# Conditioned RMS norm, GEGLU up-projection, and quantized down-projection with residual addition

A Trainium2 kernel in Tile, and a series of changes to it. Each change is traced through the code, then its result is given.

The kernel normalizes tokens, scales them by a vector made from `cond`, multiplies them by `up_w` in blocks of 128 gate rows and 128 value rows, applies a gated GELU, and then multiplies the rounded result by a ternary form of `down_w` before adding the residual. Each weight block is scaled by a power of two (`iv`), combined into sums for a seven-product scheme, split (block and sums) into high and low F16 parts and spilled to `s_dram` for later batches. For the first batch, `first_batch` prepares blocks a few steps ahead while `plain_half` multiplies the current one. The mean absolute value of `down_w` comes from eight parts staged in `R[:, 1]`, summed one by one by `d_sum` into the columns of `wsum` and reduced by `d_total`. The schedule is manual, so each engine takes its instructions in the order of the code, and waits follow from the reads and writes of tiles.

## The inputs

The reference program's inputs, by name, type and shape:

~~~text
x: float32 [4, 1024, 512]
cond_256: float32 [4, 128]
L0_cond_norm_w: float32 [512, 128]
L0_cond_up_w: float32 [4096, 512]
L0_cond_down_w: float32 [512, 2048]
~~~

## The kernel

This version passes the check below. Parts that the changes do not touch are left out, as marked.

~~~python
from contextlib import ExitStack
from itertools import islice, zip_longest
import concourse.bass as bass
import concourse.tile as tile
from concourse import bass_isa, mybir
from concourse.masks import make_identity
from concourse._compat import with_exitstack
F32 = mybir.dt.float32
F16 = mybir.dt.float16
BF16 = mybir.dt.bfloat16
F8 = mybir.dt.float8e4
I32 = mybir.dt.int32
AF = mybir.ActivationFunctionType
ALU = mybir.AluOpType
AX = mybir.AxisListType
PSUM = bass.MemoryType.PSUM
P = 128
EXPONENT = 0x7F800000
MAGIC = 1.5 * 2.0**23
EPS = 1e-6
W_UP = 2.0**12
X_UP = 2.0**8
C_ALL = 7
PLACE = {4: 0, 5: 1, 6: 2, 2: 3, 3: 4, 0: 5, 1: 6}
Y_FROM, Y_TO = 3, 5
W_AT = {
# ... lines 27 to 39 left out
):
    nc = tc.nc
    PE, ACT, DVE, POOL, SP = nc.tensor, nc.scalar, nc.vector, nc.gpsimd, nc.sync
    B, S, D = x.shape
    C = cond.shape[1]
    FF = down_w.shape[1]
    TOK = 512
    HALF = D // 2
    NA = TOK // P
    NK = D // P
    NJ = FF // P
# ... lines 51 to 53 left out
    cpool = ctx.enter_context(tc.tile_pool(name="const", bufs=1))
    sm = ctx.enter_context(tc.tile_pool(name="small", bufs=2))
    wpool = ctx.enter_context(tc.tile_pool(name="work", bufs=2))
    psum = ctx.enter_context(tc.tile_pool(name="psum", bufs=2, space=PSUM))
    ident = cpool.tile([P, P], F32, name="ident")
    neghalf = cpool.tile([P, 4], F32, name="neghalf")
    DVE.memset(neghalf, -0.5)
    emask = cpool.tile([P, 2], I32, name="emask")
    DVE.memset(emask, EXPONENT)
    undo = cpool.tile([P, 4], F32, name="undo")
    DVE.memset(undo[:, :2], 1.0 / W_UP)
    DVE.memset(undo[:, 2:], 0.5 / W_UP)
    undo_up, undo_sum = undo[:, :2], undo[:, 2:]
    unmagic = cpool.tile([P, 1], F32, name="unmagic")
    DVE.memset(unmagic, -MAGIC)
    one = cpool.tile([P, 1], F32, name="one")
    DVE.memset(one, 1.0)
    ones = one.to_broadcast([P, P])
    R = cpool.tile([P, 2, NA * 2048], F32, name="R")
    M_AT = NA * C_ALL * HALF
    NSLOT = NJ + 2
    H = cpool.tile([P, NSLOT, 2, TOK], F32, name="H")
    wd = cpool.tile([P, 2, 4, NJ // 2, P], BF16, name="wd")
    wd8 = wd.bitcast(F8).rearrange("p c k j (o y) -> p c k j o y", y=2)
    SXY = cpool.tile([P, 2, 7, 2, HALF], F16, name="SXY")
    s_dram = tc.dram_tile([NJ, P, 7 * 2 * HALF], F16, name="s_dram")
    col, row = H[:, 8, 0, :32], H[:, 8, 0, 32:64]
    DVE.memset(col[:, 0:1], 0.0)
# ... lines 82 to 85 left out
    for n in range(0, P, 32):
        c = slice(n, n + 32)
        DVE.tensor_tensor(ident[c, c], row[c], col[c], ALU.is_equal)
    warm = H[:, 9, 0].bitcast(F16)[:, :TOK]
    DVE.memset(warm, 0.0)
    am_dram = tc.dram_tile([B, 2 * TOK], F32, name="am_dram")
    rows_dram = tc.dram_tile([NK * B, P], F32, name="rows_dram")
    def t_view(b):
        v = R[:, b % 2].bitcast(F16)[:, : NA * C_ALL * 2 * HALF]
        return v.rearrange("p (a c l k t) -> p a c l k t", a=NA, c=C_ALL, l=2, k=2)
    def q_view(b):
        v = R[:, b % 2].bitcast(BF16)
        return v.rearrange("p (a h j t) -> p a h j t", a=NA, h=2, j=NJ)
    def m_view(b, h):
        return R[:, b % 2, M_AT + TOK * h : M_AT + TOK * (h + 1)]
    XP = R[:, 0, 0:4096].bitcast(F16)
    XP = XP.rearrange("p (l k t) -> p l k t", l=2, k=NK)
    S_more = R[:, 0, 4096 : 4096 + 7 * HALF].bitcast(F16).rearrange(
        "p (c w f) -> p c w f", c=7, w=2
    )
    A21 = R[:, 0, 6144 : 6144 + 768].bitcast(F16).rearrange("p (n w f) -> p n w f", n=3, w=2)
    FAST = NJ - 2
    T0 = wd.bitcast(F16).rearrange("p a b c d -> p (a b c d)")
    T0 = T0.rearrange("p (c l k t) -> p c l k t", c=4, l=2, k=2)
    def s_tile(g):
        if g >= NJ:
            return SXY[:, (g + 1) % 2]
        return S_more if g % 3 == 2 else SXY[:, g % 3]
    def h_slots(g, n=1):
        s = g % NSLOT
        return H[:, s : s + n]
    def pow2_floor(t):
        ti = t.bitcast(I32)
        m = emask[: t.shape[0], : t.shape[-1]]
        DVE.tensor_tensor(ti, ti, m, ALU.bitwise_and)
    def bank(tag, bufs, shape=None, name=None):
        return psum.tile(shape or [P, TOK], F32, name=name or tag, tag=tag, bufs=bufs)
    def po_bank(name, shape=None):
        return bank("po", 3, shape, name)
    scT = cpool.tile([P, NK, B], F32, name="scT")
    dx = cpool.tile([P, B], F32, name="dx")
    ux = cpool.tile([P, B], F32, name="ux")
# ... lines 128 to 151 left out
    def cond_first_row():
        pc = bank("B", 1, name="pc")
        PE.matmul(pc[:, :C], ones[:1, :], cn[:1], start=True, stop=True)
        return pc
    def cond_scale(b, rows):
        for k in range(NK):
            DVE.scalar_tensor_tensor(
                dots, nw[:, k], 1.0, rows[:, :C], ALU.mult, ALU.mult, accum_out=scT[:, k, b : b + 1]
            )
    def cond_largest(b0, b1):
# ... lines 162 to 164 left out
        mx = sm.tile([P, B], F32, name=f"mx_{b0}", tag="mx")[:, : b1 - b0]
        DVE.tensor_reduce(
            mx, v.rearrange("p k b -> p b k"), AX.X, ALU.max, apply_absolute_value=True
        )
        return mx
    def cond_over(mx, b0, b1, tag):
        pm = bank(tag, {"po": 3}.get(tag, 2), [B, P], f"pm_{b0}")[: b1 - b0]
        PE.transpose(pm, mx, ident)
        return pm
    def cond_range_steps(pm, b0, b1):
        n = b1 - b0
        dg = sm.tile([B, B], F32, name=f"dg_{b0}", tag="dg")[:n, :n]
        yield dg
        d4 = sm.tile([B, 1], F32, name=f"d4_{b0}", tag="d4")[:n]
        DVE.tensor_reduce(d4, pm, AX.X, ALU.max)
        yield
        DVE.tensor_scalar(d4, d4, 1e-30, None, ALU.max)
        yield
        pow2_floor(d4)
        yield
        DVE.tensor_scalar(dg, ident[:n, :n], d4, 1.0 / X_UP, ALU.mult, ALU.mult)
    def cond_range(pm, b0, b1):
        steps = cond_range_steps(pm, b0, b1)
        dg = next(steps)
        in_turn(steps)
        return dg
    def cond_spread(dg, b0, b1, tag):
        n = b1 - b0
        pd = bank(tag, {"po": 3}.get(tag, 2), [P, B], f"pd_{b0}")[:, :n]
        PE.matmul(pd, ones[:n, :], dg, start=True, stop=True)
        return pd
    def cond_undo(pd, b0, b1):
        DVE.reciprocal(ux[:, b0:b1], pd)
        if b0 == 0:
            DVE.tensor_scalar(scT[:, :, 0], scT[:, :, 0], ux[:, 0:1], None, ALU.mult)
        DVE.tensor_copy(dx[:, b0:b1], pd)
    def cond_rows():
        pr = po_bank("pr", [NK * B, P])
        PE.transpose(pr, scT.rearrange("p k b -> p (k b)"), ident)
        rows = sm.tile([NK * B, P], F32, name="rows", bufs=1)
        DVE.tensor_copy(rows, pr)
        SP.dma_start(out=rows_dram, in_=rows)
    def cond_load_scale(b):
        sc = wpool.tile([P, D], F32, name=f"sc_{b}", tag="sc", bufs=1)
        SP.dma_start(
            out=sc.rearrange("p (k q) -> p k q", k=NK),
            in_=rows_dram.rearrange("(k b) q -> b k q", b=B)[b].partition_broadcast(P),
        )
        return sc
    def cond_bring(b, sc):
        DVE.tensor_scalar(sc, sc, ux[:, b : b + 1], None, ALU.mult)
    sw = cpool.tile([P, NJ, 2], F32, name="sw")
    sg0 = sm.tile([P, NJ, 2], F32, name="sg_0", tag="sg")
    up_v = up_w.rearrange("(t j p) d -> j p t d", t=2, p=P)
    W_SLOT = {1: 12, 2: 13, 0: 14}
    W_EARLY = {3: 11, 4: 6, 5: 7, 6: 9, 7: 10, 8: 11}
    ROW_SLOT = {2: 16, 3: 8, 4: 15, 5: 16}
    iv = {}
    pw = {}
    def wn(j):
        return H[:, W_EARLY.get(j, W_SLOT[j % 3])]
    sf = H[:, 17].rearrange("p t (n f) -> p (t n) f", n=2)
    def w_load(j, ts=(1, 0)):
        if j > 2:
            SP.dma_start(out=wn(j), in_=up_v[j])
            return
        for t in ts:
            SP.dma_start(out=wn(j)[:, t], in_=up_v[j][:, t])
    BY_SUM = 3
    def row_place(j):
        return H[:, ROW_SLOT.get(j, 15 + j % 2)]
    def w_largest(j, t0=0, t1=2):
        t = slice(t0, t1)
        am = sm.tile([P, 2], F32, name=f"wam_{j}_{t0}", tag="wam")[:, t]
        if j >= BY_SUM:
            for n in range(2):
                jk = row_place(j).bitcast(F16)[:, n, :D]
                ACT.activation(jk, wn(j)[:, n], AF.Abs, accum_out=am[:, n : n + 1])
            return am
        DVE.tensor_reduce(am, wn(j)[:, t], AX.X, ALU.max, apply_absolute_value=True)
        return am
    def w_factor_steps(j, am, t0=0, t1=2):
        t = slice(t0, t1)
        pow2_floor(am)
        yield
        DVE.scalar_tensor_tensor(
            sw[:, j, t], am, 2.0**-100, (undo_sum if j >= BY_SUM else undo_up)[:, t], ALU.max, ALU.mult
        )
        yield
        if j not in iv:
            iv[j] = sm.tile([P, 2], F32, name=f"iv_{j}", tag="iv", bufs=3)
        DVE.reciprocal(iv[j][:, t], sw[:, j, t])
    def in_turn(*steps):
        for _ in zip_longest(*steps):
            pass
    def w_factor(j, am, t0=0, t1=2):
        in_turn(w_factor_steps(j, am, t0, t1))
    def w_range(j, t0=0, t1=2):
        w_factor(j, w_largest(j, t0, t1), t0, t1)
    def w_gain(j):
        if j < 3:
            DVE.tensor_tensor(sg0[:, j, :], sw[:, j, :], dx[:, 0:1].to_broadcast([P, 2]), ALU.mult)
        elif j % 2 == 0 or j == NJ - 1:
            c = slice(j - 1, j + 1)
            DVE.tensor_scalar(sg0[:, c], sw[:, c], dx[:, 0:1], None, ALU.mult)
    ROWS = 2
    LATE = 6
    def w_scale(j, ts=(1, 0), eng=None):
        eng = eng or (ACT if j >= ROWS else POOL)
        for t in ts:
            w, r = wn(j)[:, t], iv[j][:, t : t + 1]
            if eng is ACT:
                ACT.activation(w, w, AF.Copy, scale=r)
            else:
                eng.tensor_scalar(w, w, r, 1.0, ALU.mult, ALU.mult)
    def w_turn(j, banks=None, ts=(1, 0)):
        if j not in pw:
            pw[j] = banks or [po_bank(f"pw_{j}_{t}") for t in (1, 0)]
        for t in ts:
            n = 1 - t
            for k in range(NK):
                PE.transpose(
                    pw[j][n][:, k * P : (k + 1) * P], wn(j)[:, t, k * P : (k + 1) * P], ident
                )
    def a_parts(j):
        s = s_tile(j)
        return s[:, 5:7], s[:, 3] if j >= ROWS else A21[:, j % 3], s[:, 4]
    def w_rows(j):
        v = row_place(j).bitcast(F16).rearrange("p t d -> p (t d)")
        n = v.rearrange("p (n w f) -> p n w f", n=4, w=2)
        f = wn(j).rearrange("p t (n f) -> p (t n) f", n=2)
        c = slice(int(j >= FAST), 4)
        ACT.copy(n[:, c, 0], f[:, c])
        DVE.tensor_tensor(n[:, c, 1], f[:, c], n[:, c, 0], ALU.subtract)
        SP.dma_start_transpose(
            s_tile(j)[:, 3 + c.start : 7].rearrange("p n w (k f) -> p (n w k) f", k=2),
            n[:, c].rearrange("p n w f -> p (n w f)"),
        )
    def w_high(j, ts=(1, 0)):
        gate, a21, a22 = a_parts(j)
        g, v = (p.rearrange("p (n f) -> p n f", n=2) for p in pw[j])
        if 1 in ts:
            ACT.copy(gate[:, :, 0], g)
        if 0 in ts:
            ACT.copy(a21[:, 0], v[:, 0])
            ACT.copy(a22[:, 0], v[:, 1])
    def w_low(j, ts=(1, 0)):
        gate, a21, a22 = a_parts(j)
        g, v = (p.rearrange("p (n f) -> p n f", n=2) for p in pw[j])
        if 1 in ts:
            DVE.tensor_tensor(gate[:, :, 1], g, gate[:, :, 0], ALU.subtract)
        if 0 in ts:
            DVE.tensor_tensor(a21[:, 1], v[:, 0], a21[:, 0], ALU.subtract)
            DVE.tensor_tensor(a22[:, 1], v[:, 1], a22[:, 0], ALU.subtract)
    def s_sums(j, eng=POOL):
        v = wn(j).rearrange("p t (n f) -> p t n f", n=2)
        a11, a12, a21, a22 = v[:, 1, 0], v[:, 1, 1], v[:, 0, 0], v[:, 0, 1]
        eng.tensor_tensor(sf[:, 0], a21, a22, ALU.add)
        eng.tensor_tensor(sf[:, 2], a11, a21, ALU.subtract)
        eng.tensor_tensor(sf[:, 1], sf[:, 0], a11, ALU.subtract)
        eng.tensor_tensor(sf[:, 3], a12, sf[:, 1], ALU.subtract)
    s_rows = {}
    def s_parts(j):
        if j >= FAST:
            if j not in s_rows:
                s_rows[j] = [
                    wpool.tile([P, 2, 2, HALF], F16, name=f"s_rows_{j}_{n}", tag="xr") for n in range(2)
                ]
            return [(s_rows[j][n], sf[:, 2 * n : 2 * n + 2]) for n in range(2)]
        s = s_tile(j)
        s4 = A21[:, j % 3 : j % 3 + 1] if j >= ROWS else s[:, 3:4]
        return (s[:, 0:3], sf[:, 0:3]), (s4, sf[:, 3:4])
    def s_high(j):
        for s, f in s_parts(j):
            ACT.copy(s[:, :, 0], f)
    def s_low(j, eng):
        for s, f in s_parts(j):
            eng.tensor_tensor(s[:, :, 1], f, s[:, :, 0], ALU.subtract)
    def s_spill(j):
        def out(c0, c1, v):
            SP.dma_start(
                out=s_dram[j, :, c0 * 2 * HALF : c1 * 2 * HALF],
                in_=v.rearrange("p c w f -> p (c w f)"),
            )
# ... lines 349 to 360 left out
    def s_turn(j):
        for n in range(2):
            SP.dma_start_transpose(
                s_tile(j)[:, 2 * n : 2 * n + 2].rearrange("p c w (k f) -> p (c w k) f", k=2),
                s_rows[j][n].rearrange("p c w f -> p (c w f)"),
            )
    def s_load(g, c0, c1, turn=False):
        s, d = s_tile(g)[:, c0:c1], s_dram[g % NJ, :, c0 * 2 * HALF : c1 * 2 * HALF]
        if turn:
            SP.dma_start_transpose(s.rearrange("p c w (k f) -> p (c w k) f", k=2), d)
        else:
            SP.dma_start(out=s.rearrange("p c w f -> p (c w f)"), in_=d)
    def s_load_x(g, between=()):
        s_load(g, Y_TO, C_ALL)
        for f in between:
            f()
        s_load(g, 0, Y_FROM, True)
    def s_load_y(g):
        s_load(g, Y_FROM + 1, Y_TO)
        s_load(g, Y_FROM, Y_FROM + 1, True)
    wmean = cpool.tile([P, 1], F32, name="wmean")
    wsc = cpool.tile([P, 1], F32, name="wsc")
    wsum = cpool.tile([P, 2 * NK], F32, name="wsum")
    HF = FF // 2
    ND = 2 * NK
    def d_part(n):
        return R[:, 1, n * HF : (n + 1) * HF]
    def d_at(n):
        return n // 4 + 2 * (n % 2), n // 2 % 2, n % 2
    def d_load(n):
        c, u, _ = d_at(n)
        SP.dma_start(out=d_part(n), in_=down_w[c * P : (c + 1) * P, u * HF : (u + 1) * HF])
    def d_sum(n):
        jk = wpool.tile([P, HF], BF16, name=f"djk_{n}", tag="gm", bufs=1)
        ACT.activation(jk, d_part(n), AF.Abs, accum_out=wsum[:, n : n + 1])
    def d_total():
        part = sm.tile([P, 1], F32, name="wpart", bufs=1)
        DVE.tensor_reduce(part, wsum, AX.X, ALU.add)
        return part
    def d_mean(part):
        pm = po_bank("pmean", [P, 1])
        PE.matmul(pm, ones, part, start=True, stop=True)
        DVE.tensor_scalar(wmean, pm, 1.0 / (D * FF), 1e-5, ALU.mult, ALU.max)
        DVE.reciprocal(wsc, wmean)
    dn = {}
    tn = {}
    def d_fetch(n):
        if n == 2:
            v = H[:, NJ].rearrange("p h t -> p (h t)")
        else:
            tag = ("xn", "xt", None, "nx", "xn", "xt", "nx", "xn")[n]
            v = wpool.tile([P, HF], F32, name=f"dn_{n}", tag=tag, bufs=1)
# ... lines 413 to 415 left out
    def d_round(n):
        ACT.activation(dn[n], dn[n], AF.Copy, scale=wsc, bias=MAGIC)
    def d_sign(n):
        y = n % 2
        if y == 0:
            tn[n // 2] = wpool.tile([P, HF], BF16, name=f"tn_{n}", tag="xr")
        t8 = tn[n // 2].bitcast(F8).rearrange("p (f y) -> p f y", y=2)
        ACT.activation(t8[:, :, y], dn[n], AF.Sign, bias=unmagic, saturate=False)
    def d_turn(m):
        SP.dma_start_transpose(wd[:, m // 2, m % 2], tn[m])
    def w_block(name):
        k, y = W_AT[name]
        return wd8[:, :, k, :, :, y]
    D_SUMS = [("T1", "B12", "B11"), ("T2", "B22", "T1"), ("T3", "B22", "B12"), ("T4", "B21", "T2")]
    def d_sums(ns):
        for n, c in [(n, c) for n in ns for c in range(2)]:
            o, m, l = (w_block(name) for name in D_SUMS[n])
            DVE.tensor_tensor(o[:, c], m[:, c], l[:, c], ALU.subtract, saturate=False)
    def rsqrt(ssq, rs, eng=POOL):
        eng.tensor_scalar(ssq, ssq, 1.0 / D, EPS, ALU.mult, ALU.add)
        POOL.tensor_tensor(rs, ssq, neghalf[:, : rs.shape[-1]], ALU.pow)
    class Tokens:
        def __init__(self, b, a, at=None, nx_at=None):
            self.b, self.a = b, a
            if at is None:
                if b == 1 and a % 2:
                    v = wpool.tile([P, 2 * TOK], F32, name=f"xa_{b}_{a}", tag="am", bufs=1)
                    self.xn = v.rearrange("p (h d) -> p h d", h=2)
                else:
                    self.xn = wpool.tile([P, 2, D], F32, name=f"xn_{b}_{a}", tag="xn", bufs=1)
                self.xt = wpool.tile([P, 4, HALF], F32, name=f"xt_{b}_{a}", tag="xt", bufs=1)
# ... lines 447 to 451 left out
        def load(self):
            SP.dma_start(out=self.xn, in_=xv[self.b, self.a])
        def norm(self):
            b, a = self.b, self.a
            jk = self.xt.rearrange("p (h n) d -> p h (n d)", h=2)
            ssq = sm.tile([P, 2], F32, name=f"ssq_{b}_{a}", tag="ssq")
            self.rs = sm.tile([P, 2], F32, name=f"rs_{b}_{a}", tag="rs")
            for h in range(2):
                ACT.activation(
                    jk[:, h], self.xn[:, h], AF.Square, accum_out=ssq[:, h : h + 1]
                )
            rsqrt(ssq, self.rs)
        def scale(self, sc):
            xn, xt = self.xn, self.xt
            for h in range(2):
                r = self.rs[:, h : h + 1]
                if self.b == 1:
                    DVE.scalar_tensor_tensor(xn[:, h], xn[:, h], r, sc, ALU.mult, ALU.mult)
                else:
                    ACT.activation(xn[:, h], xn[:, h], AF.Copy, scale=r)
                    POOL.tensor_tensor(xn[:, h], xn[:, h], sc, ALU.mult)
            if self.b > 1:
                self.sums()
# ... lines 475 to 489 left out
        def high(self):
            if self.nx_at is None:
                self.nx = wpool.tile(
                    [P, C_ALL, 2, HALF], F16, name=f"nx_{self.b}_{self.a}", tag="nx", bufs=1
                )
            else:
                v = h_slots(self.nx_at, 2).bitcast(F16).rearrange("p s h t -> p (s h t)")
                self.nx = v[:, : C_ALL * 2 * HALF].rearrange(
                    "p (c l d) -> p c l d", c=C_ALL, l=2
# ... lines 499 to 501 left out
        def low(self, eng):
            for n, f in self.parts():
                eng.tensor_tensor(n[:, :, 1], f, n[:, :, 0], ALU.subtract)
        def turn(self):
            SP.dma_start_transpose(
                t_view(self.b)[:, self.a].rearrange("p c l k t -> p (c l k) t"),
                self.nx.rearrange("p c l d -> p (c l d)"),
            )
    TERMS = [(w, 1 - w, k) for w in (1, 0) for k in range(2)] + [(0, 0, k) for k in range(2)]
    FIRST = {0: (0, 0), 1: (2, 0), 2: (2, 1)}
# ... lines 512 to 542 left out
    TMP = [H[:, 5], H[:, 14], H[:, 4], H[:, 12], H[:, 8]]
    def t0_whole(m, k0, h, eng=DVE):
        v = XP[:, :, k0 : k0 + 2, h * TOK : (h + 1) * TOK]
        eng.tensor_tensor(TMP[m], v[:, 0], v[:, 1], ALU.add)
    def t0_sum(o, m, l, op, eng=DVE):
        eng.tensor_tensor(TMP[o], TMP[m], TMP[l], op)
    def t0_high(o, c):
        ACT.copy(T0[:, c, 0], TMP[o])
    def t0_low(o, c, eng=DVE):
        eng.tensor_tensor(T0[:, c, 1], TMP[o], T0[:, c, 0], ALU.subtract)
    sg = {0: sg0}
    def gains(b):
        sg[b] = sm.tile([P, NJ, 2], F32, name=f"sg_{b}", tag="sg")
        DVE.tensor_scalar(sg[b], sw, dx[:, b : b + 1], None, ALU.mult)
    def gain(g, t):
        return sg[g // NJ][:, g % NJ, t : t + 1]
    def h_half(g, h):
        return h_slots(g)[:, 0, h]
    def nothing():
        pass
    WHOLE = 6
    def plain_half(j, h, between=nothing):
        whole = j == WHOLE
        tag = ("po", 3) if whole else ("A", 2) if h or j == 1 else ("B", 1)
        pg = bank(*tag, name=f"pg_{j}_{h}")
        plain(j, 1, h, pg)
        t1 = wpool.tile([P, TOK], F32, name=f"g_{j}_{h}", tag="t1")
        ACT.activation(t1, pg, AF.Gelu, scale=gain(j, 1))
        between()
        pv = bank(*(("po", 3) if whole and not h else ("E", 2)), name=f"pv_{j}_{h}")
        plain(j, 0, h, pv)
        DVE.scalar_tensor_tensor(h_half(j, h), pv, gain(j, 0), t1, ALU.mult, ALU.mult)
    def plain_first(between):
        ps = {1: bank("B", 1, name="pg_0_0"), 0: bank("A", 2, name="pv_0_0")}
# ... lines 577 to 590 left out
        t1 = wpool.tile([P, TOK], F32, name="g_0_0", tag="t1")
        ACT.activation(t1, ps[1], AF.Gelu, scale=gain(0, 1))
        DVE.scalar_tensor_tensor(h_half(0, 0), ps[0], gain(0, 0), t1, ALU.mult, ALU.mult)
    live = {}
    def slot(
        g, x=nothing, y=nothing, z=nothing, early=nothing, mid=(nothing,) * 3, late=nothing
    ):
        up = g < B * NJ
        prev = live.pop(g - 1, None)
        def first_value():
            product(5, g, cur["A"], False, True)
            cur["t2"] = wpool.tile([P, TOK], F32, name=f"t2_{g}", tag="t2")
            ACT.copy(cur["t2"], cur["A"])
        if up:
# ... lines 605 to 612 left out
            cur["v"] = wpool.tile([P, TOK], F32, name=f"v_{g}", tag="v")
# ... lines 614 to 617 left out
            cur["t1"] = wpool.tile([P, TOK], F32, name=f"t1_{g}", tag="t1")
            ACT.activation(cur["t1"], pb, AF.Gelu, scale=gain(g, 1))
        if prev:
            product(3, g - 1, prev["A"], False, True)
            DVE.scalar_tensor_tensor(
                h_half(g - 1, 0), prev["A"], gain(g - 1, 0), prev["t1"], ALU.mult, ALU.mult
            )
        x()
# ... lines 626 to 639 left out
        if prev:
            DVE.scalar_tensor_tensor(
                h_half(g - 1, 1), prev["v"], gain(g - 1, 0), prev["t2"], ALU.mult, ALU.mult
            )
        late()
        z()
    def pair_max(b, i, h):
        v = h_slots(b * NJ + 2 * i, 2)[:, :, h].rearrange("p j t -> p t j")
        m = m_view(b, h)
        if i == 0:
            return [lambda: DVE.tensor_reduce(m, v, AX.X, ALU.max, apply_absolute_value=True)]
        gm = []
        def largest():
            gm.append(wpool.tile([P, TOK], F32, name=f"gm_{b}_{i}_{h}", tag="gm", bufs=1))
            DVE.tensor_reduce(gm[0], v, AX.X, ALU.max, apply_absolute_value=True)
        return [largest, lambda: DVE.tensor_tensor(m, m, gm[0], ALU.max)]
    ready = sm.tile([P, 1], F32, name="ready", bufs=1)
    DVE.memset(ready, 0.0)
    def get_ready():
        POOL.partition_all_reduce(ready, ready, P, bass_isa.ReduceOp.max)
    def am_tile(b):
        return wpool.tile([P, 2 * TOK], F32, name=f"am_{b}", tag="am", bufs=1)
    def token_max(b, h, am):
        c = slice(h * TOK, (h + 1) * TOK)
        POOL.partition_all_reduce(am[:, c], m_view(b, h), P, bass_isa.ReduceOp.max)
    def token_scale(h, am):
        c = slice(h * TOK, (h + 1) * TOK)
        yield 0.5, lambda: DVE.tensor_scalar(
            am[:, c], am[:, c], 1e-5, 1.0 / 127.0, ALU.max, ALU.mult
        )
        def part(n):
            c = slice(n * P, (n + 1) * P)
            return lambda: DVE.reciprocal(am[:, c], am[:, c])
        for n in range(h * NA, (h + 1) * NA):
            yield 0.9, part(n)
    FOLD = 16
    def token_row(h, am):
        few = sm.tile([P, TOK // FOLD], F32, name=f"few_{h}", tag="few")[:FOLD]
        v = am[0:1, h * TOK : (h + 1) * TOK]
        SP.dma_start(out=few, in_=v.rearrange("o (p n) -> o p n", p=FOLD))
        return few
    def token_fold(h, few):
        row = wpool.tile([P, TOK], F32, name=f"row_{h}", tag="gm", bufs=1)[0:1]
        DVE.tensor_scalar(few, few, 1e-5, 1.0 / 127.0, ALU.max, ALU.mult)
        DVE.reciprocal(few, few)
        SP.dma_start(out=row.rearrange("o (p n) -> o p n", p=FOLD), in_=few)
        return row
    def token_spread(b, h, row, am):
        c = slice(h * TOK, (h + 1) * TOK)
        POOL.partition_broadcast(am[:, c], row, P)
        SP.dma_start(out=am_dram[b : b + 1, c], in_=row)
    def token_turn(b, am, h0=0, h1=2):
        c = slice(h0 * TOK, h1 * TOK)
        SP.dma_start(out=am_dram[b : b + 1, c], in_=am[0:1, c])
    def token_undo(b, dq, h0=0, h1=2):
# ... lines 695 to 697 left out
        def bring():
            DVE.reciprocal(dq[:, n], dq[:, n])
            DVE.tensor_scalar(dq[:, n], dq[:, n], wmean, None, ALU.mult)
        return bring
    def grid_of(b, i, h):
        return h_slots(b * NJ + 2 * i, 2)[:, :, h], q_view(b)[:, :, h, 2 * i : 2 * i + 2]
    def by_tile(v):
        return v.rearrange("p j (a t) -> p a j t", a=NA)
    def quant_scale(b, i, h, s):
        v, _ = grid_of(b, i, h)
        r = s[:, h * TOK : (h + 1) * TOK].rearrange("p (o t) -> p o t", o=1)
        DVE.tensor_tensor(v, v, r.to_broadcast([P, 2, TOK]), ALU.mult)
    def quant_round(b, i, h):
        v, q = grid_of(b, i, h)
        DVE.tensor_scalar(q, by_tile(v), MAGIC, MAGIC, ALU.add, ALU.subtract)
    def quant_up(b, i, h):
        v, _ = grid_of(b, i, h)
        ACT.activation(v, v, AF.Copy, bias=MAGIC)
    def quant_down(b, i, h):
        v, q = grid_of(b, i, h)
        ACT.activation(q, by_tile(v), AF.Copy, bias=-MAGIC)
    def rows_of(b, h, a):
        r = b * S + h * TOK + a * P
        return slice(r, r + P)
    def down_load(b, h, a):
        xr = wpool.tile([P, D], F32, name=f"xr_{b}_{h}_{a}", tag="xr")
        SP.dma_start(out=xr, in_=xf[rows_of(b, h, a), :])
        return xr
# ... lines 726 to 735 left out
    def down_end(b, h, a, po, xr, dq, c=slice(None), eng=SP):
        n = h * NA + a
        DVE.scalar_tensor_tensor(xr, po, dq[:, n : n + 1], xr, ALU.mult, ALU.add)
        eng.dma_start(out=of[rows_of(b, h, a), c], in_=xr)
    class Pair:
        def __init__(self, b, a):
            self.b, self.a = b, a
            self.s = {}
        def part(self, h, u, dt=BF16):
            v = R[:, self.b % 2].bitcast(dt)
            v = v.rearrange("p (a h u n) -> p a h u n", a=NA, h=2, u=2)
            return v[:, self.a, h, u]
        def sum1(self, place):
            self.s[1] = place.bitcast(BF16)
            DVE.tensor_tensor(self.s[1], self.part(1, 0), self.part(1, 1), ALU.add)
        def sums(self, place2=None, place4=None):
            a11, a12, a21 = self.part(0, 0), self.part(0, 1), self.part(1, 0)
            self.s[2] = place2.bitcast(F16) if place2 is not None else self.part(0, 0, F16)
            self.s[4] = place4.bitcast(F16) if place4 is not None else self.part(0, 1, F16)
            DVE.tensor_tensor(a21, a11, a21, ALU.subtract)
            DVE.tensor_tensor(self.s[2], self.s[1], a11, ALU.subtract)
# ... lines 757 to 795 left out
        def onto(self, h, v, c):
            n = h * NA + self.a
            xr = self.xrs[h][:, c]
            DVE.scalar_tensor_tensor(xr, v, self.dq[:, n : n + 1], xr, ALU.mult, ALU.add)
    ctx.enter_context(tc.manual_schedule())
    start_t = sm.tile([P, 1], F32, name="start_t", bufs=1)
    eps = sm.tile([P, 1], F32, name="eps", bufs=1)
# ... lines 803 to 807 left out
    def first_load(n, m=1):
        SP.dma_start(
            out=X0[:, n : n + m],
            in_=xf[n * P : (n + m) * P, :].rearrange("(s p) d -> p s d", p=P),
        )
    ssq0 = sm.tile([P, 8], F32, name="ssq0", bufs=1)
    rs0 = sm.tile([P, 8], F32, name="rs0", bufs=1)
    def first_sum(n, eng=ACT):
        v, j, a = X0[:, n], junk[:, n % 4], ssq0[:, n : n + 1]
        if eng is ACT:
            ACT.activation(j, v, AF.Square, accum_out=a)
        else:
            eng.scalar_tensor_tensor(j, v, 1.0, v, ALU.mult, ALU.mult, accum_out=a)
    def rsqrt_root(n, m):
        z = sm.tile([P, m], F32, name=f"newton_{n}", bufs=1)
        ACT.activation(z, ssq0[:, n : n + m], AF.Sqrt, scale=1.0 / D, bias=eps)
        return z
    def rsqrt_steps(n, m, z):
        t, y = ssq0[:, n : n + m], rs0[:, n : n + m]
        ms = sm.tile([P, m], F32, name=f"mean_sq_{n}", bufs=1)
        DVE.reciprocal(y, z)
        yield
        DVE.tensor_scalar(ms, t, 1.0 / D, EPS, ALU.mult, ALU.add)
        yield
        DVE.tensor_tensor(z, y, y, ALU.mult)
        yield
        DVE.scalar_tensor_tensor(z, z, -0.5, ms, ALU.mult, ALU.mult)
        yield
        DVE.scalar_tensor_tensor(y, z, 1.5, y, ALU.add, ALU.mult)
    def first_scale(n, eng):
        r = rs0[:, n : n + 1]
        if eng is ACT:
            ACT.activation(X0[:, n], X0[:, n], AF.Copy, scale=r)
        else:
            eng.tensor_scalar(X0[:, n], X0[:, n], r, 1.0, ALU.mult, ALU.mult)
    def first_turn(n, pts):
        for k in range(NK):
            c = (n % NA) * P
            PE.transpose(pts[k][:, c : c + P], X0[:, n, k * P : (k + 1) * P], ident)
    def first_high(h, k, pt):
        c = slice(h * TOK, (h + 1) * TOK)
        ACT.activation(XP[:, 0, k, c], pt, AF.Copy, scale=scT[:, k, 0:1])
    def first_low(h, k, pt, eng=DVE):
        c = slice(h * TOK, (h + 1) * TOK)
        eng.scalar_tensor_tensor(
            XP[:, 1, k, c], pt, scT[:, k, 0:1], XP[:, 0, k, c], ALU.mult, ALU.subtract
        )
    def keep_warm(n):
        pz = bank("A", 2, name="pz")
        for i in range(n):
            PE.matmul(pz, warm[:, :P], warm, start=True, stop=True)
# ... lines 859 to 928 left out
    D_SUM = {0: (4, 5), 1: (6, 7), 2: (2, 3), 3: (0, 1)}
    D_LATE = [
# ... lines 931 to 935 left out
    D_MOVES = {
# ... lines 937 to 950 left out
        (2, 1): [lambda: t0_whole(1, 2, 0), lambda: t0_sum(4, 1, 0, ALU.subtract)],
        (3, 0): [
            lambda: t0_high(3, 3), lambda: t0_high(0, 2),
            lambda: t0_low(2, 1), lambda: t0_low(3, 3), lambda: t0_low(0, 2),
        ],
        (5, 1): [lambda: t0_high(4, 0), lambda: t0_low(4, 0)],
    }
    D_MEAN = 4
    TOKENS = {5: 0, 7: 1, 9: 2, 11: 3}
    LARGEST = {
        4: ((0, 0), (0, 1)), 5: ((1, 0), (1, 1)), 7: ((2, 0), (2, 1)), 9: ((3, 0), (3, 1)),
        13: ((4, 0), (4, 1)), 14: ((5, 0), (5, 1)), 15: ((6, 0), (6, 1)),
    }
    toks = {}
    def largest(j):
        for i, h in LARGEST.get(j, ()):
            for f in pair_max(0, i, h):
                f()
    def next_tokens(j):
        if j in TOKENS:
            toks[j] = toks[j + 1] = Tokens(1, TOKENS[j])
            toks[j].load()
    def t0_steps(j, h):
        for f in T0_STEPS.get((j, h), ()):
            f()
    def s_all(j):
        s_high(j)
        s_low(j, POOL)
        s_spill(j)
    def first_batch(j, sc):
        if j + 2 <= LATE:
            w_load(j + 4)
        if j >= 3:
            next_tokens(j + 2)
        t = toks.get(j)
        odd = t is not None and j not in TOKENS
        ahead = j + 2 >= FAST
        n = j + 2
        rows = LATE <= n < NJ
        if j + 1 < LATE:
            s_sums(j + 1)
        elif rows:
            s_sums(n, DVE if n >= FAST else POOL)
        if j + 3 < NJ:
            w_range(j + 3)
            w_gain(j + 3)
        plain_half(j, 0)
        for m in D_SUM[2] if j == 3 else ():
            d_sum(m)
        if j == D_MEAN:
            part = d_total()
        largest(j)
        t0_steps(j, 1)
        if n < LATE:
            w_scale(n)
            w_rows(n)
        if j + 1 < LATE:
            s_all(j + 1)
        if j + 2 == FAST:
            s_high(FAST)
            s_low(FAST, POOL)
            s_turn(FAST)
        if j == 12:
            d_fetch(0)
        if t and not odd:
            t.norm()
        if t and not odd:
            t.scale(sc)
            if j < 11:
                t.sums()
        if j + 2 > LATE and j + 5 < NJ:
            w_load(j + 5)
        if odd:
            t.high()
            t.low(DVE)
        if odd and j + 2 < FAST:
            t.turn()
        plain_half(j, 1)
        t0_steps(j, 2)
        if j + 2 == FAST:
            s_spill(FAST)
        if j + 2 > FAST:
            s_high(j + 2)
            s_low(j + 2, POOL)
            s_turn(j + 2)
            d_fetch(1)
            s_spill(j + 2)
            toks[j - 1].turn()
        if j == 3:
            pd = cond_spread(dg, 1, B, "po")
            cond_undo(pd, 1, B)
            cond_rows()
        if j == D_MEAN:
            d_mean(part)
        own = rows and j + 1 >= LATE and not ahead
        rows = rows and not ahead
        def next_rows():
            if LATE <= j + 3 < NJ:
                w_scale(j + 3)
                w_rows(j + 3)
# ... lines 1051 to 1061 left out
        elif rows:
            s_sums(n)
            s_all(n)
            w_load(j + 5)
        for n in D_SUM.get(j, ()):
            d_sum(n)
        if j == NJ - 3:
            s_load_x(NJ)
# ... lines 1070 to 1079 left out
        def y():
            if last:
                d_sign(1)
        def z():
            largest(j)
# ... lines 1085 to 1110 left out
        d_load(n)
    first_scale(6, ACT)
    first_scale(7, DVE)
    w_range(2)
    w_gain(2)
    plain_half(1, 0, other_half)
    w_load(4)
    w_load(5)
    s_sums(0)
    w_scale(2)
    w_range(3)
    w_gain(3)
    w_rows(2)
    s_all(0)
    s_sums(1)
    plain_half(0, 1)
    w_scale(3)
    mx = cond_largest(1, B)
    w_rows(3)
    s_all(1)
    s_sums(2)
    t0_steps(1, 1)
    plain_half(1, 1)
    w_range(4)
    w_gain(4)
    t0_high(2, 1)
    w_scale(4)
    t0_steps(2, 0)
    for n in D_SUM[0]:
        d_sum(n)
    plain_half(2, 0)
    pm = cond_over(mx, 1, B, "po")
    w_load(6)
    for n in (0, 1):
        d_load(n)
    w_range(5)
    w_gain(5)
    dg = cond_range(pm, 1, B)
    w_rows(4)
    s_all(2)
    s_sums(3)
    t0_steps(2, 1)
    for n in D_SUM[1]:
        d_sum(n)
    plain_half(2, 1)
    t0_steps(3, 0)
    s_all(3)
    for j in range(3, FAST):
        if j == 4:
            sc = cond_load_scale(1)
        if j == 5:
            cond_bring(1, sc)
        first_batch(j, sc if j >= 4 else None)
    for j in range(FAST, NJ):
        first_fast(j)
    PIECES = [
        (0, 0), (0, 1), (1, 0), (1, 1), (2, 0), (2, 1), (3, 1), (4, 1), (5, 1), (6, 1), (7, 1),
        (3, 0), (4, 0), (5, 0), (6, 0), (7, 0),
    ]
    BY_VECTOR = {(0, 0), (0, 1), (1, 0), (4, 0), (6, 0), (7, 0), (7, 1)}
    DOWN = {10: 0, 11: 1, 12: 2, 13: 3}
    SLOT_US = 9.07
    PAIR_US = 6.2 - 5.1
    D_SUM_AT = {(1, 9): ((0,), (2,)), (1, 10): ((1, 3), ())}
    D_SUM_US = 2.3
    OWN_US = 3.0
    class Filler:
        def __init__(self):
            self.items = []
        def add(self, slot, cost, f, due=None):
            self.items.append((slot, cost, f, due))
        def run(self, now, budget):
            n = 0
            while n < len(self.items):
                slot, cost, f, due = self.items[n]
                assert due is None or now <= due, (now, due)
                if slot > now or (cost > budget and due != now):
                    n += 1
                    if slot <= now:
                        break
                    continue
                del self.items[n]
                budget -= cost
                f(now)
            return budget
    AFTER = {"x": "y", "y": "z"}
    def after(now, n=1):
        j, p = now
        for _ in range(n):
            j, p = (j, AFTER[p]) if p in AFTER else (j + 1, "x")
        return j, p
    def add_pair(dve, act, b, i, h, at, then=None):
        steps = pair_max(b, i, h)
        for n, f in enumerate(steps):
            def go(now, f=f, last=n == len(steps) - 1):
                f()
                if last and then:
                    then(now)
# ... lines 1209 to 1222 left out
    def old_places(a):
        if a == 0:
            v = wpool.tile([P, 2, D], F32, name="sq_0", tag="xn", bufs=1)
            u = wpool.tile([P, 4, HALF], F32, name="sr_0", tag="xt", bufs=1)
# ... lines 1227 to 1229 left out
        if a == 1:
            v = wpool.tile([P, C_ALL, 2, HALF], F16, name="sq_1", tag="nx", bufs=1)
# ... lines 1232 to 1237 left out
    for b in range(1, B):
# ... lines 1239 to 1242 left out
        dq = state[b - 1] = sm.tile([P, 2 * NA], F32, name=f"dq_{b}", tag="dq")
# ... lines 1244 to 1273 left out
                def make(a=a, at=at, nx_at=nx_at, b=b):
                    toks[a] = Tokens(b + 1, a, at, nx_at)
                    toks[a].load()
# ... lines 1277 to 1287 left out
        for j in range(NJ):
            g = b * NJ + j
            down = b + 1 < B and j in DOWN
            if down:
                pair, a = pairs[j], DOWN[j]
                xrs = [down_load(b - 1, h, a) for h in range(2)]
            early_sums, late_sums = D_SUM_AT.get((b, j), ((), ()))
            left = SLOT_US + PAIR_US * down - OWN_US + 0.4
            more = D_SUM_US * len(late_sums) + 0.7 * (j + 1 == min(DOWN) and b + 1 < B)
            left -= D_SUM_US * len(early_sums) + more
            mine = {p: [sum(c[e] for _, c in steps.get((j, p), ())) for e in range(2)] for p in "xyz"}
            left -= sum(mine[p][0] for p in "xyz")
            act_left = {"x": 2.7, "y": 2.2 if down or b == 1 and j in (5, 6) else 1.1, "z": 0}
            def run(p):
                nonlocal left
                for f, _ in steps.get((j, p), ()):
                    f()
                if p == "x":
# ... lines 1306 to 1311 left out
            def early():
                if down:
                    pair.first([po_bank(f"po_{b}_{a}_{n}") for n in range(3)])
                    pair.sums(None, h_slots(g)[:, 0, 1])
                d_sums(early_sums)
            def next_pair():
                if b + 1 < B and j + 1 in DOWN:
                    pairs[j + 1] = Pair(b - 1, DOWN[j + 1])
                    pairs[j + 1].sum1(h_slots(g + 1)[:, 0, 0])
            def more_sums():
                next_pair()
                d_sums(late_sums)
# ... lines 1324 to 1332 left out
            def loads():
                if NJ + 2 <= g + 2 < B * NJ:
                    moves = D_MOVES.get(j, ()) if b == 1 else ()
                    s_load_x(
                        g + 2, [lambda f=f, n=n: f(n) for f, n in moves]
# ... lines 1338 to 1361 left out
    dq = sm.tile([P, 2 * NA], F32, name="dq_end", tag="dq")
    last = NJ // 2 - 1
    XO = SXY.rearrange("p s c w f -> p (s c w f)").bitcast(F32)
    OLD_AT = {(0, 1): 1792, (1, 1): 2304, (0, 2): 2816, (1, 2): 0, (0, 3): 512}
# ... lines 1366 to 1383 left out
    def old_first(a):
        old[a].first(old_banks(a))
    def old_third(a):
        old[a].third([old_x[h, a] for h in range(2)], state[b - 1])
# ... lines 1388 to 1390 left out
    def half_max(h):
        for f in pair_max(b, last, h):
            f()
        token_max(b, h, am)
# ... lines 1395 to 1412 left out
                def rounds(i=i):
                    quant_up(b, i, h)
                    quant_down(b, i, h)
                yield rounds
    XR = R[:, (b - 1) % 2, 0 : 2 * NA * D].rearrange("p (n d) -> p n d", d=D)
    def last_loads():
        for n in range(2 * NA):
            SP.dma_start(out=XR[:, n], in_=xf[rows_of(b, n // NA, n % NA), :])
    work = list(half_steps(0))
    def do(*ns):
        for n in ns:
            work[n]()
# ... lines 1425 to 1480 left out
_INS = ["x", "cond_256", "L0_cond_norm_w", "L0_cond_up_w", "L0_cond_down_w"]
_OUTS = [((4, 1024, 512), "float32")]
def kernel(**inputs):
# ... lines 1484 to 1490 left out
    for name in _INS:
        a = _np.ascontiguousarray(inputs[name])
        arrays[f"in_{name}_dram"] = a
        args.append(nc.dram_tensor(f"in_{name}_dram", a.shape, _mybir.dt.from_np(a.dtype), kind="ExternalInput").ap())
    for i, (shape, dtype) in enumerate(_OUTS):
        dt = _mybir.dt.from_np(_np.dtype(dtype))
        args.append(nc.dram_tensor(f"out_{i}_dram", shape, dt, kind="ExternalOutput").ap())
# ... lines 1498 to 1503 left out
~~~

## The check

Each version is built for the chip and then run in the instruction-level simulator with its race detector on. The run must end, and the outputs must be finite and agree with the reference within bounds. A version can fail by a data race (a PSUM bank conflict among them), a semaphore race, a deadlock, NaN or inf, wrong values, a read of memory that it has not written, or a refusal by the build. The simulator fills memory that was never written with NaN and refuses most reads of bytes that still belong to an earlier tile. Tile gives a tile its slot at its first write; tiles of one tag take their slots in the order in which the code first writes them, while other ready work may be reordered; a deadlock over slots is found when the kernel is built.

## Change 1, to the kernel above

~~~diff
--- before.py
+++ after.py
@@ -230,17 +230,9 @@
             return
         for t in ts:
             SP.dma_start(out=wn(j)[:, t], in_=up_v[j][:, t])
-    BY_SUM = 3
-    def row_place(j):
-        return H[:, ROW_SLOT.get(j, 15 + j % 2)]
     def w_largest(j, t0=0, t1=2):
         t = slice(t0, t1)
         am = sm.tile([P, 2], F32, name=f"wam_{j}_{t0}", tag="wam")[:, t]
-        if j >= BY_SUM:
-            for n in range(2):
-                jk = row_place(j).bitcast(F16)[:, n, :D]
-                ACT.activation(jk, wn(j)[:, n], AF.Abs, accum_out=am[:, n : n + 1])
-            return am
         DVE.tensor_reduce(am, wn(j)[:, t], AX.X, ALU.max, apply_absolute_value=True)
         return am
     def w_factor_steps(j, am, t0=0, t1=2):
@@ -248,7 +240,7 @@
         pow2_floor(am)
         yield
         DVE.scalar_tensor_tensor(
-            sw[:, j, t], am, 2.0**-100, (undo_sum if j >= BY_SUM else undo_up)[:, t], ALU.max, ALU.mult
+            sw[:, j, t], am, 2.0**-100, undo_up[:, t], ALU.max, ALU.mult
         )
         yield
         if j not in iv:
@@ -290,7 +282,7 @@
         s = s_tile(j)
         return s[:, 5:7], s[:, 3] if j >= ROWS else A21[:, j % 3], s[:, 4]
     def w_rows(j):
-        v = row_place(j).bitcast(F16).rearrange("p t d -> p (t d)")
+        v = H[:, ROW_SLOT.get(j, 15 + j % 2)].bitcast(F16).rearrange("p t d -> p (t d)")
         n = v.rearrange("p (n w f) -> p n w f", n=4, w=2)
         f = wn(j).rearrange("p t (n f) -> p (t n) f", n=2)
         c = slice(int(j >= FAST), 4)
~~~

The change drops the `BY_SUM` path, so `w_largest` takes the largest absolute value on the Vector engine for every block and `w_factor_steps` always multiplies by `undo_up`. Two things are to be checked: whether the scaled blocks and their sums in `s_sums` stay within the range of `F16`, and whether `sw` and `iv` still undo each other for every block.

`tensor_reduce` leaves in `am` the largest magnitude of each row, and `pow2_floor` keeps only its exponent bits, so every weight of the row is below 2·`am`. With `undo_up` at 1/4096, `iv` is at most 4096/`am`, and `w_scale` brings each weight below 8192. In `s_sums`, `sf[:, 0]` and `sf[:, 2]` hold two such terms (below 16384), `sf[:, 1]` three (24576) and `sf[:, 3]` four (32768). F16 reaches 65504, so the copies in `w_rows` and `s_high` stay finite.

`sw[:, j, t]` is written first, and the next step takes `DVE.reciprocal(iv[j][:, t], sw[:, j, t])` of that same slice. The masked maximum, 2^-100 and 2^-12 are all powers of two, so `sw` is one and `iv` inverts it exactly. `w_gain` builds `sg0` from the same `sw` for every block. The removed `jk` output in the row slot had no reader, and `w_rows` still takes the same slot of `H` and writes it before its transposing DMA reads it.

Verdict: it passes the check.

Result: the version passed the check.

## Change 2, to the kernel above

~~~diff
--- before.py
+++ after.py
@@ -995,8 +995,6 @@
             w_range(j + 3)
             w_gain(j + 3)
         plain_half(j, 0)
-        for m in D_SUM[2] if j == 3 else ():
-            d_sum(m)
         if j == D_MEAN:
             part = d_total()
         largest(j)
@@ -1155,6 +1153,8 @@
     plain_half(2, 1)
     t0_steps(3, 0)
     s_all(3)
+    for n in D_SUM[2]:
+        d_sum(n)
     for j in range(3, FAST):
         if j == 4:
             sc = cond_load_scale(1)
~~~

The change moves the two `d_sum` calls of `D_SUM[2]` from the middle of `first_batch(3, ...)` to just before the loop that calls `first_batch`. Two things are to be checked: whether `d_part(2)` and `d_part(3)` are loaded when the moved calls read them, and whether the `gm` buffer passes from tile to tile in the new order without a wait that cannot end.

Between the new place and the old one, `first_batch(3, ...)` runs `w_load(7)`, `next_tokens(5)`, `s_sums(4)`, `w_range(6)`, `w_gain(6)` and `plain_half(3, 0)`. Their outputs are `H`, token and PSUM tiles, small factors and `t1`; none calls `d_load` or writes `R[:, 1]`. Every load ahead of the old place is therefore also ahead of the new one, and each `ACT.activation` in `d_sum` waits for the transfer into the bytes it reads.

The tag `gm` has `bufs=1`. Its order is `djk_4`, `djk_5`, `djk_6`, `djk_7`, `djk_2`, `djk_3`, `djk_0`, `djk_1`, exactly as it was, because no crossed line makes a `gm` tile: `LARGEST` starts at 4, and its pair 0 uses none. Each `djk` tile has a single accessor, the activation that writes it. The next one waits for an activation earlier on the same engine's queue, so that wait can end. Columns 2 and 3 of `wsum` are written ahead of the loop, before `d_total` at `D_MEAN = 4`.

Verdict: it passes the check.

Result: the version passed the check.

## Change 3, on top of change 1

~~~diff
--- before.py
+++ after.py
@@ -987,8 +987,6 @@
             w_range(j + 3)
             w_gain(j + 3)
         plain_half(j, 0)
-        for m in D_SUM[2] if j == 3 else ():
-            d_sum(m)
         if j == D_MEAN:
             part = d_total()
         largest(j)
@@ -1147,6 +1145,8 @@
     plain_half(2, 1)
     t0_steps(3, 0)
     s_all(3)
+    for n in D_SUM[2]:
+        d_sum(n)
     for j in range(3, FAST):
         if j == 4:
             sc = cond_load_scale(1)
~~~

The change moves the two `d_sum` calls of `D_SUM[2]` out of `first_batch` to just before its loop, in the version where `w_largest` always reduces on the Vector engine. Two things are to be checked: whether the loads of `d_part(2)` and `d_part(3)` come ahead of the moved calls, and whether all columns of `wsum` are written before `d_total` reads them.

The moved calls pass over the head of `first_batch(3, ...)`: `w_load(7)` into `H[:, 10]`, the token load from `next_tokens(5)`, `s_sums(4)` into `sf`, `w_range(6)`, here a `DVE.tensor_reduce` plus factor steps, `w_gain(6)`, and `plain_half(3, 0)`. No `d_load` stands among them and none writes `R[:, 1]`. The loads of parts 2 and 3 that preceded the old place precede the new one, and each activation still waits for its own part to land.

`wsum` has eight columns. `D_SUM[0]` fills 4 and 5 before `plain_half(2, 0)`, `D_SUM[1]` fills 6 and 7 before `plain_half(2, 1)`, the moved loop fills 2 and 3, and the end of `first_batch(3, ...)` fills 0 and 1 through `D_SUM.get(j, ())`. `d_total` reduces at j = 4, after all eight, and its read waits for those writes. The `gm` buffer of the junk outputs serves the same sequence of tiles, each touched only by its own activation, so its single slot passes on freely.

Verdict: it passes the check.

Result: the version passed the check.
